# A change to a kernel

A Trainium2 kernel in Tile for eight cores. Each change is traced through the code before it is run; then its result is given, and at the end why.

## The inputs

From the reference program:

~~~python
kernel_name = 'mk_sandwich_d2_jaxref_r8_72d48a'
~~~

The reference program's inputs, by name, type and shape, before any split over the cores:

~~~text
L0_attn_x: bfloat16 [8, 512, 128]
L0_attn_ln1_w: bfloat16 [6, 128]
L0_attn_ln1_b: bfloat16 [6, 128]
L0_attn_wq: bfloat16 [6, 128, 128]
L0_attn_wk: bfloat16 [6, 128, 128]
L0_attn_wv: bfloat16 [6, 128, 128]
L0_attn_wo: bfloat16 [6, 128, 128]
L0_attn_bo: bfloat16 [6, 128]
L0_attn_ln2_w: bfloat16 [6, 128]
L0_attn_ln2_b: bfloat16 [6, 128]
L0_attn_w1: bfloat16 [6, 128, 512]
L0_attn_w2: bfloat16 [6, 512, 128]
L0_ffn_W_fc: bfloat16 [512, 128]
L0_ffn_W_proj: bfloat16 [128, 512]
L1_attn_Win: bfloat16 [128, 128]
L1_attn_bin_: bfloat16 [128]
L1_attn_A_log: bfloat16 [128, 64]
L1_attn_B: bfloat16 [128, 64]
L1_attn_C: bfloat16 [128, 64]
L1_attn_Dp: bfloat16 [128]
L1_attn_dt: bfloat16 [128]
L1_attn_Wout: bfloat16 [128, 128]
L1_attn_bout: bfloat16 [128]
L1_ffn_W_r: bfloat16 [128, 128]
L1_ffn_W_k: bfloat16 [128, 128]
L1_ffn_W_v: bfloat16 [128, 128]
L1_ffn_mu_r: bfloat16 [128]
L1_ffn_mu_k: bfloat16 [128]
~~~

## The kernel

This version passes the check below. Parts that the changes do not touch are left out, as marked.

~~~python
import math
import numpy as np
import ml_dtypes
import concourse.bass as bass
import concourse.tile as tile
from concourse import mybir
F = mybir.ActivationFunctionType
A = mybir.AluOpType
AX = mybir.AxisListType
BF = mybir.dt.bfloat16
# ... lines 11 to 16 stand in the diff
def input_shard_spec():
    return {
        "L0_attn_x": (SH, None, None),
        "L1_attn_A_log": (SH, None),
        "L1_attn_B": (SH, None),
        "L1_attn_C": (SH, None),
        "L1_attn_Dp": (SH,),
        "L1_attn_dt": (SH,),
    }
def _spike_thresholds():
    def count(y):
        m, c = 0.0, 0
        for _ in range(5):
# ... lines 30 to 33 left out
    for k in range(1, 6):
        lo, hi = 0.0, 4.0
        for _ in range(80):
            mid = 0.5 * (lo + hi)
            lo, hi = (lo, mid) if count(mid) >= k else (mid, hi)
        th.append(hi)
    return th
def _consts():
# ... lines 42 to 45 left out
    small = np.concatenate([eye, cen, blk, 0.5 * cen, np.kron(np.eye(8), np.ones((16, 1)))], axis=1).astype(bf)
# ... lines 47 to 51 left out
    fwd = np.stack([np.cos(ang), np.sin(ang)], axis=1).reshape(128, 2 * 4 * 512).astype(bf)
# ... lines 53 to 55 left out
    inv = (np.stack([np.cos(ang2), np.sin(ang2)], axis=1) / 512).reshape(128, 2 * 4 * 512).astype(bf)
    return small, fwd, inv
def kernel(tc, ins, outs):
# ... lines 59 to 64 left out
    H2 = range(2)
    with (
        tc.sbuf_pool(name="cst", bufs=1) as cst,
        tc.sbuf_pool(name="wrk", bufs=2) as wrk,
        tc.psum_pool(name="ps", bufs=1) as ps,
        nc.allow_low_precision(reason="bf16 branches"),
        nc.allow_non_contiguous_dma("weights"),
    ):
        V, S, G, T = nc.vector, nc.scalar, nc.gpsimd, nc.tensor
        def mm(out, lhsT, rhs, start=True, stop=True, **k):
            return T.matmul(out, lhsT, rhs, start=start, stop=stop, skip_group_check=True, **k)
        def bank(name, dt=F32, w=512):
            return ps.tile([128, w], dt, name=name, tag="w", bufs=5)
        def bgbank(name, dt=F32, w=512):
            return ps.tile([128, w], dt, name=name, tag="bg", bufs=1)
        def flat(ap):
            return ap.rearrange("p a b -> p (a b)")
# ... lines 82 to 84 left out
        x0 = cst.tile([128, 4, 128], BF, name="x0")
# ... lines 86 to 88 left out
        I, C, BLK, CH, HB = small[:, 0:128], small[:, 128:256], small[:, 256:384], small[:, 384:512], small[:, 512:520]
        rowsA = cst.tile([12, 128], BF, name="rowsA")
        rowsB = cst.tile([22, 128], BF, name="rowsB")
        wqkv = cst.tile([128, 6, 3, 128], BF, name="wqkv")
        wo2 = cst.tile([128, 6, 5, 128], BF, name="wo2")
        w1 = cst.tile([128, 6, 512], BF, name="w1")
# ... lines 95 to 113 left out
        binr = cst.tile([1, 128], BF, name="binr")
        D(binr[:], ins["L1_attn_bin_"][:].unsqueeze(0))
        dpr = cst.tile([1, 16], BF, name="dpr")
        D(dpr[:], ins["L1_attn_Dp"][:].unsqueeze(0))
        ssm = cst.tile([8, 3, 2, 64], BF, name="ssm")
# ... lines 119 to 122 left out
        fcw = cst.tile([128, 4, 128], BF, name="fcw")
        D(fcw[:], ins["L0_ffn_W_fc"].rearrange("(b f) c -> f b c", b=4))
        pjw = cst.tile([128, 512], BF, name="pjw")
        D(pjw[:], ins["L0_ffn_W_proj"][:, :])
        sq5 = cst.tile([128, 5, 128], BF, name="sq5")
        for k, n in enumerate(("L1_attn_Win", "L1_attn_Wout", "L1_ffn_W_r", "L1_ffn_W_k", "L1_ffn_W_v")):
            D(sq5[:, k], ins[n][:, :])
        fwd = cst.tile([128, 2, 4, 512], BF, name="fwd")
        D(fwd[:].rearrange("p a b c -> p (a b c)"), fwd_d[:, :])
# ... lines 132 to 137 left out
        eps = const("eps", 1e-5)
        eps25 = const("eps25", 25e-5)
        eps4 = const("eps4", 4e-5)
        oc = const("oc", 1.0 / 128, BF)
        o1 = const("o1", 1.0, BF, 128)
        nth = cst.tile([128, 5], F32, name="nth")
        for k in range(5):
            V.memset(nth[:, k:k + 1], -float(TH[k]))
        bs = cst.tile([128, 4, 6], F32, name="bs")
# ... lines 147 to 150 left out
        for h in H2:
            sl = slice(2 * h, 2 * h + 2)
            for t in (2 * h, 2 * h + 1):
                V.bn_stats(bs[:, t, :], x0[:, t, :])
            for t in (2 * h, 2 * h + 1):
                V.bn_aggr(mv[:, t, :], bs[:, t, :])
            S.activation(lv0[:, sl], mv[:, sl, 1], F.Ln, bias=eps[:, 0:1])
            S.activation(rs0[:, sl], lv0[:, sl], F.Exp, scale=-0.5)
        Ir = cst.tile([128, 128], F32R, name="Ir")
        V.tensor_copy(Ir[:], I)
        for t in range(4):
            V.tensor_scalar(h0[:, t, :], x0[:, t, :], mv[:, t, 0:1], rs0[:, t:t + 1], op0=A.subtract, op1=A.mult)
        Z = [ps.tile([128, 512], F32, name=f"Z{h}", tag="Z", bufs=2) for h in H2]
        def enter():
            for h in H2:
                for t in range(2):
                    mm(Z[h][:, t * 128:t * 128 + 128], h0[:, 2 * h + t, :], Ir[:], start=t == 0)
        enter()
        ZA = [z[:, 0:256] for z in Z]
        def columns(rows, n, name):
            p = bgbank(name + "_p", BF, 1024)
            T.transpose(p[:, 0:n], rows[:], I[0:n, 0:n])
            v = cst.tile([128, n], F32, name=name)
            V.tensor_copy(v[:], p[:, 0:n])
            b = cst.tile([128, n], BF, name=name + "b")
            V.tensor_copy(b[:], p[:, 0:n])
            return v, b
        vA, vAb = columns(rowsA, 12, "vA")
        last = [None]
# ... lines 180 to 243 stand in the diff
                while k >= 1:
                    dst = tr[:, :, at:at + k]
# ... lines 246 to 295 stand in the diff
                    kT = bank("kT")
                    mm(kT[:, 0:256], wf[:, 1, :], xs[h])
                    V.tensor_reduce(km[:, h:h + 1], kT[:, 0:256], axis=AX.X, op=A.max, negate=True)
                V.tensor_tensor(km[:, 2:3], km[:, 0:1], km[:, 1:2], op=A.min)
# ... lines 300 to 521 stand in the diff
                    hp = bank("hp2")
                    mm(hp[:, 0:256], fcT[:, b * 128:b * 128 + 128], z)
# ... lines 524 to 530 stand in the diff
            for h in H2:
                for b in range(4):
                    mm(yp[h][:, 0:256], pjT[:, b * 128:b * 128 + 128], h2s[h][b][:], start=b == 0, stop=b == 3)
            for k in range(5):
                for h in H2:
                    sk = wrk.tile([128, 256], BF, name="sk", tag=f"sk{h}", bufs=3)
                    if h == 0:
                        V.tensor_scalar(sk[:], yp[h][:, 0:256], float(TH[k]), None, op0=A.is_gt)
# ... lines 539 to 549 stand in the diff
                for t in range(2):
                    mm(up[:, t * 128:t * 128 + 128], z[:, t * 128:t * 128 + 128], winT, start=t == 0)
                V.tensor_tensor(u[:, 2 * h:2 * h + 2], up[:, 0:256].rearrange("p (a b) -> p a b", a=2), binb[:].unsqueeze(1).to_broadcast([128, 2, 128]), op=A.add)
            ufs = [bank("uf") for g in H2]
            for g in H2:
                for fb in range(2):
                    for cs in range(2):
                        at = (2 * fb + cs) * 128
                        for t in range(4):
                            f0 = (2 * g + fb) * 128
                            mm(ufs[g][:, at:at + 128], fwd[:, cs, t, f0:f0 + 128], u[:, t, :], start=t == 0 and fb == 0 and cs == 0)
            yts = [bank("yt") for h in H2]
            for g in H2:
                p = ufs[g]
                us = wrk.tile([128, 2, 2, 128], BF, name="us")
                S.activation(us[:].rearrange("p a b c -> p (a b c)"), p[:], F.Copy)
                pa = wrk.tile([128, 2, 2, 128], BF, name="pa")
                pb = wrk.tile([128, 2, 2, 128], BF, name="pb")
                V.tensor_tensor(pa[:], us[:], KRR[:, 2 * g:2 * g + 2], op=A.mult)
                V.tensor_tensor(pb[:], us[:], KII[:, 2 * g:2 * g + 2], op=A.mult)
                yr = wrk.tile([128, 2, 128], BF, name="yr")
                yi = wrk.tile([128, 2, 128], BF, name="yi")
                V.tensor_tensor(yr[:], pa[:, :, 0], pb[:, :, 1], op=A.subtract)
                V.tensor_tensor(yi[:], pa[:, :, 1], pb[:, :, 0], op=A.add)
                for cs, y in ((0, yr), (1, yi)):
# ... lines 575 to 591 stand in the diff
            (ra, rb), (ka, kb) = mixes
            bsb, rps, ovs, st = [None, None], [None, None], [None, None], [None, None]
            for h in (1, 0):
                fo = bgbank("fo")
                for t in range(2):
                    dst = fo[:, t * 128:t * 128 + 128]
                    mm(dst, I, x0[:, 2 * h + t, :], start=t == 0)
                    for tk in (t1, t2, t3):
                        mm(dst, tk[h][:, t * 128:t * 128 + 128], Ir[:], start=False)
                b_ = wrk.tile([128, 256], F32, name="bsb", tag=f"bsb{h}")
                S.activation(b_[:], fo[:, 0:256], F.Copy)
                bsb[h] = b_
            for h in (1, 0):
                rp, kp = bank("rp"), bank("kp")
# ... lines 606 to 618 left out
                S.activation(kr[:], kp[:, 0:256], F.Relu)
                V.tensor_tensor(k2[:], kr[:], kr[:], op=A.mult)
                rg = wrk.tile([128, 256], F32, name="rg", tag=f"rg{h}")
                last[0] = S.activation(rg[:], rp[:, 0:256], F.Tanh, scale=0.5)
                vv = bank("vv")
                for t in range(2):
                    mm(vv[:, t * 128:t * 128 + 128], k2[:, t * 128:t * 128 + 128], wvT, start=t == 0)
                ov = wrk.tile([128, 2, 128], F32, name="ov", tag=f"ov{h}")
                V.scalar_tensor_tensor(flat(ov[:]), rg[:], 1.0, vv[:, 0:256], op0=A.add, op1=A.mult)
                ovs[h] = ov
            table("natural_log_exp_and_others")
            for h in (1, 0):
# ... lines 631 to 638 left out
                S.activation(l_[:], m2[:, :, 1], F.Ln, bias=eps4[:, 0:1])
                r_ = wrk.tile([128, 2], F32, name="r4", tag=f"r4{h}")
                S.activation(r_[:], l_[:], F.Exp, scale=-0.5)
                t4 = wrk.tile([128, 2, 128], F32, name="t4", tag=f"t4{h}")
                for t in range(2):
                    V.tensor_scalar(t4[:, t, :], ov[:, t, :], m2[:, t, 0:1], r_[:, t:t + 1], op0=A.subtract, op1=A.mult)
                V.tensor_tensor(mine[h][:], flat(t4[:]), bsb[h][:], op=A.add)
# ... lines 646 to 654 left out
        with tc.collective(replica_groups=GROUP, shared_outs=[every[1][:], every[0][:]], sems=2) as cc:
            n_ = [cc.remote_dma_broadcast_einops(every[h][:], mine[h][:], remote_sem=cc.sems[h], repeat="R p f -> S p R f") for h in (1, 0)]
# ... lines 657 to 660 left out
~~~

## The check

Each version is built for the chip and then run in the instruction-level simulator with its race detector on. The run must end, and the outputs must be finite and agree with the reference within bounds. A version can fail by a data race, a semaphore race, a deadlock, NaN or inf, wrong values, a read of memory that it has not written, or a refusal by the build. The simulator fills memory that was never written with NaN and refuses most reads of bytes that still belong to an earlier tile. Tile gives a tile its slot at its first write; tiles of one tag take their slots in the order in which the code first writes them, while other ready work may be reordered; a deadlock over slots is found when the kernel is built.

## Change 1, to the kernel above

~~~diff
--- before.py
+++ after.py
@@ -11,6 +11,7 @@
 F32 = mybir.dt.float32
 F32R = mybir.dt.float32r
 DEPTH = 6
+FILLS = (4, 2, 2)
 NLIM, QLIM = 70.0, 12.0
 GROUP = [list(range(8))]
 SH = ("core_a", "core_b", "hbm")
@@ -180,64 +181,64 @@
         def table(name):
             ld = S.preload_act_table_set(name)
             tc.add_manual_dep(ld.ins, last[0].ins.name, mybir.DependencyInfo(mybir.DependencyClass.NoSync, mybir.DependencyReason.DATA))
-        def ln(h, src, cb=None, out=None, fine=False, e=eps):
-            cp = wrk.tile([128, 256], F32 if fine else BF, name="cp", tag=f"cp{h}{fine}")
-            sq = wrk.tile([128, 256], BF, name="sq", tag=f"sq{h}")
-            def copy():
+        def fill(n):
+            if n:
+                spare = bank("spare")
+                for _ in range(n):
+                    mm(spare[:, 0:128], I, C)
+        def lns(srcs, cb=None, outs_=(None, None), fine=False, e=eps, slot=lambda n: None, fills=(0, 0, 0)):
+            cp, sq, r, lv, rs, res = [], [], [], [], [], []
+            for h in H2:
+                sq.append(wrk.tile([128, 256], BF, name="sq", tag=f"sq{h}"))
+                S.activation(sq[h][:], srcs[h], F.Square, bias=0.0 if cb is None else cb)
+            for h in H2:
+                cp.append(wrk.tile([128, 256], F32 if fine else BF, name="cp", tag=f"cp{h}{fine}"))
                 if cb is None:
-                    V.tensor_copy(cp[:], src)
+                    V.tensor_copy(cp[h][:], srcs[h])
                 else:
-                    V.tensor_scalar(cp[:], src, cb, None, op0=A.add)
-            if True:
-                S.activation(sq[:], src, F.Square, bias=0.0 if cb is None else cb)
-                copy()
-            else:
-                copy()
-                V.tensor_tensor(sq[:], cp[:], cp[:], op=A.mult)
-            r = bank("lnr")
-            for t in range(2):
-                mm(r[:, 256 + t:257 + t], sq[:, t * 128:t * 128 + 128], oc[:])
-            spare = bank("spare")
-            for _ in range(6):
-                mm(spare[:, 0:128], I, sq[:, 0:128])
-            lv = wrk.tile([128, 2], F32, name="lv", tag=f"lv{h}")
-            S.activation(lv[:], r[:, 256:258], F.Ln, bias=e[:, 0:1])
-            rs = wrk.tile([128, 2], F32R if fine else BF, name="rs", tag=f"rs{h}{fine}")
-            last[0] = S.activation(rs[:], lv[:], F.Exp, scale=-0.5)
-            for t in range(2):
-                mm(r[:, t * 128:t * 128 + 128], rs[:, t:t + 1].to_broadcast([128, 128]), Ir[:] if fine else I)
-            if out is None:
-                out = wrk.tile([128, 256], F32R if fine else BF, name="xn", tag=f"xn{h}{fine}")[:]
-            a, b = cp[:], r[:, 0:256]
-            if len(out.shape) == 3:
-                a, b = (v.rearrange("p (a b) -> p a b", a=2) for v in (a, b))
-            V.tensor_tensor(out, a, b, op=A.mult)
-            return out
+                    V.tensor_scalar(cp[h][:], srcs[h], cb, None, op0=A.add)
+            slot("p")
+            slot("d")
+            for h in H2:
+                fill(fills[h])
+                r.append(bank("lnr"))
+                for t in range(2):
+                    mm(r[h][:, 256 + t:257 + t], sq[h][:, t * 128:t * 128 + 128], oc[:])
+            fill(fills[2])
+            for h in H2:
+                lv.append(wrk.tile([128, 2], F32, name="lv", tag=f"lv{h}"))
+                S.activation(lv[h][:], r[h][:, 256:258], F.Ln, bias=e[:, 0:1])
+                rs.append(wrk.tile([128, 2], F32R if fine else BF, name="rs", tag=f"rs{h}{fine}"))
+                last[0] = S.activation(rs[h][:], lv[h][:], F.Exp, scale=-0.5)
+            slot("a")
+            for h in H2:
+                for t in range(2):
+                    mm(r[h][:, t * 128:t * 128 + 128], rs[h][:, t:t + 1].to_broadcast([128, 128]), Ir[:] if fine else I)
+                o = outs_[h]
+                if o is None:
+                    o = wrk.tile([128, 256], F32R if fine else BF, name="xn", tag=f"xn{h}{fine}")[:]
+                a, b = cp[h][:], r[h][:, 0:256]
+                if len(o.shape) == 3:
+                    a, b = (v.rearrange("p (a b) -> p a b", a=2) for v in (a, b))
+                V.tensor_tensor(o, a, b, op=A.mult)
+                res.append(o)
+            return res
         If = cst.tile([128, 128], F32, name="If")
         G.tensor_copy(If[:], I)
-        bqs = cst.tile([128, 6, 4], F32, name="bqs")
-        def prep_a(i):
-            wf = cst.tile([128, 3, 128], BF, name=f"wf{i}")
+        bqs = cst.tile([128, 6, 2], F32, name="bqs")
+        P = [{} for _ in range(DEPTH)]
+        def prep_pool(i):
+            d = P[i]
             E = V if i == 0 else G
-            E.tensor_scalar(flat(wf[:]), flat(wqkv[:, i]), vA[:, i:i + 1], 1.0, op0=A.mult, op1=A.mult)
-            pb = bgbank("pq")
-            mm(pb[:, 0:1], wqkv[:, i, 0, :], vAb[:, 6 + i:7 + i])
-            mm(pb[:, 1:2], wqkv[:, i, 2, :], vAb[:, 6 + i:7 + i])
-            sqw = wrk.tile([128, 256], BF, name="sqw")
-            G.tensor_tensor(sqw[:], flat(wf[:])[:, 0:256], flat(wf[:])[:, 0:256], op=A.mult)
-            bq = bqs[:, i, :]
-            V.tensor_copy(bq[:, 0:2], pb[:, 0:2])
-            return dict(wf=wf, bq=bq, sqw=sqw)
-        def prep_b(i, d, cb):
-            E = V if i == 0 else G
-            l2w, l2b, bo = vBs[0][:, i:i + 1], vBs[1][:, 6 + i:7 + i], vBs[1][:, 12 + i:13 + i]
+            l2w = vBs[0][:, i:i + 1]
+            if i:
+                prep_wf(i)
             woc = cst.tile([128, 5, 128], BF, name=f"woc{i}")
             smm = wrk.tile([128, 5], F32, name="smm")
             if i == 0:
                 sm = wrk.tile([128, 5], F32, name="sm")
                 V.tensor_reduce(sm[:], wo2[:, i], axis=AX.X, op=A.add)
                 V.tensor_scalar(smm[:], sm[:], 1.0 / 128, None, op0=A.mult)
-                V.tensor_tensor(woc[:], wo2[:, i], smm[:].unsqueeze(2).to_broadcast([128, 5, 128]), op=A.subtract)
             else:
                 tr = wrk.tile([128, 5, 128], F32, name="tr")
                 src, k, at = wo2[:, i], 64, 0
@@ -246,50 +247,72 @@
                     G.tensor_tensor(dst, src[:, :, 0:k], src[:, :, k:2 * k], op=A.add)
                     src, at, k = dst, at + k, k // 2
                 G.tensor_scalar(smm[:].unsqueeze(2), src, 1.0 / 128, 1.0, op0=A.mult, op1=A.mult)
-                G.tensor_tensor(woc[:], wo2[:, i], smm[:].unsqueeze(2).to_broadcast([128, 5, 128]), op=A.subtract)
+            E.tensor_tensor(woc[:], wo2[:, i], smm[:].unsqueeze(2).to_broadcast([128, 5, 128]), op=A.subtract)
             w1f = cst.tile([128, 512], BF, name=f"w1f{i}")
             E.tensor_scalar(w1f[:], w1[:, i], l2w, 0.99, op0=A.mult, op1=A.mult)
-            pb = bgbank("pb")
-            for k in range(2):
-                mm(pb[:, 10 + k:11 + k], d["sqw"][:, k * 128:k * 128 + 128], o1[:, 0:1])
-            V.tensor_copy(d["bq"][:, 2:4], pb[:, 10:12])
+            d.update(woc=woc, w1f=w1f)
+        def prep_wf(i):
+            wf = cst.tile([128, 3, 128], BF, name=f"wf{i}")
+            (V if i == 0 else G).tensor_scalar(flat(wf[:]), flat(wqkv[:, i]), vA[:, i:i + 1], 1.0, op0=A.mult, op1=A.mult)
+            P[i]["wf"] = wf
+        def u1(i):
+            pb = P[i]["pb"] = bank("pq")
+            for k, w in enumerate((0, 2)):
+                mm(pb[:, k:k + 1], wqkv[:, i, w, :], vAb[:, 6 + i:7 + i], start=k == 0)
             for b in range(4):
-                mm(pb[:, b:b + 1], w1[:, i, b * 128:b * 128 + 128], l2b)
+                mm(pb[:, 2 + b:3 + b], w1[:, i, b * 128:b * 128 + 128], vBs[1][:, 6 + i:7 + i], start=False)
+        def u2(i):
+            pb = P[i].pop("pb")
+            V.tensor_copy(bqs[:, i], pb[:, 0:2])
             b1 = cst.tile([128, 4], F32, name=f"b1{i}")
-            V.tensor_scalar(b1[:], pb[:, 0:4], 0.99, None, op0=A.mult)
-            bb = wrk.tile([128, 5], BF, name="bb")
-            V.tensor_copy(bb[:, 0:4], pb[:, 0:4])
-            V.tensor_copy(bb[:, 4:5], d["bq"][:, 1:2])
-            mm(pb[:, 8:9], woc[:, 0, :], bb[:, 4:5], stop=False)
-            mm(pb[:, 8:9], C, bo, start=False)
+            V.tensor_scalar(b1[:], pb[:, 2:6], 0.99, None, op0=A.mult)
+            bb = cst.tile([128, 5], BF, name=f"bb{i}")
+            V.tensor_copy(bb[:], pb[:, 1:6])
+            P[i].update(bq=bqs[:, i], b1=b1, bb=bb)
+        def u3(i):
+            pl, bb, woc = P["bg"], P[i]["bb"], P[i]["woc"]
+            mm(pl[:, 256:257], woc[:, 0, :], bb[:, 0:1], start=i == 1)
+            mm(pl[:, 256:257], C, vBs[1][:, 12 + i:13 + i], start=False)
             for b in range(4):
-                mm(pb[:, 9:10], woc[:, 1 + b, :], bb[:, b:b + 1], start=b == 0, stop=b == 3)
+                mm(pl[:, 257:258], woc[:, 1 + b, :], bb[:, 1 + b:2 + b], start=False)
+        def u4(i):
+            pl = P["bg"]
             cbs = cst.tile([128, 2], F32, name=f"cbs{i}")
-            if cb is None:
-                V.tensor_copy(cbs[:, 0:1], pb[:, 8:9])
+            if i == 0:
+                V.tensor_copy(cbs[:, 0:1], pl[:, 256:257])
             else:
-                V.tensor_tensor(cbs[:, 0:1], pb[:, 8:9], cb, op=A.add)
-            V.scalar_tensor_tensor(cbs[:, 1:2], pb[:, 9:10], 0.01, cbs[:, 0:1], op0=A.mult, op1=A.add)
-            pt = bgbank("pt", BF, 1024)
+                V.tensor_tensor(cbs[:, 0:1], pl[:, 256:257], P[i - 1]["cf"], op=A.add)
+            V.scalar_tensor_tensor(cbs[:, 1:2], pl[:, 257:258], 0.01, cbs[:, 0:1], op0=A.mult, op1=A.add)
+            P[i].update(ca=cbs[:, 0:1], cf=cbs[:, 1:2])
+        def u5(i):
+            pt = P[i]["pt"] = bgbank("pt", BF, 1024)
             for b in range(4):
                 T.transpose(pt[:, b * 128:b * 128 + 128], w1[:, i, b * 128:b * 128 + 128], I)
-            w1t = wrk.tile([128, 512], BF, name="w1t")
-            S.activation(w1t[:], pt[:, 0:512], F.Copy)
-            pl = bgbank("pl")
+        def u6(i):
+            w1t = P[i]["w1t"] = cst.tile([128, 512], BF, name=f"w1t{i}")
+            S.activation(w1t[:], P[i].pop("pt")[:, 0:512], F.Copy)
+        def u7(i):
             for b in range(4):
-                mm(pl[:, 0:128], w1t[:, b * 128:b * 128 + 128], woc[:, 1 + b, :], start=b == 0, stop=b == 3)
-            lin = cst.tile([128, 128], BF, name=f"lin{i}")
-            V.tensor_scalar(lin[:], pl[:, 0:128], l2w, 0.01, op0=A.mult, op1=A.mult)
-            d.update(w1f=w1f, woc=woc, b1=b1, lin=lin, ca=cbs[:, 0:1], cf=cbs[:, 1:2])
-        P = [prep_a(0)]
+                mm(P["bg"][:, 0:128], P[i]["w1t"][:, b * 128:b * 128 + 128], P[i]["woc"][:, 1 + b, :], start=b == 0)
+        def u8(i):
+            lin = P[i]["lin"] = cst.tile([128, 128], BF, name=f"lin{i}")
+            V.tensor_scalar(lin[:], P["bg"][:, 0:128], vBs[0][:, i:i + 1], 0.01, op0=A.mult, op1=A.mult)
+        P = dict(enumerate(P))
+        prep_wf(0)
         vs = [cst.tile([128, 2, 128], BF, name=f"vs{h}") for h in H2]
         vBs = []
-        def layer(i, safe=False, between=None):
+        plan = {}
+        def layer(i, safe=False, fills=FILLS):
+            def at(where):
+                def go(eng=""):
+                    if not safe:
+                        for f in plan.pop((i, where + eng), ()):
+                            f()
+                return go
             d = P[i]
             wf = d["wf"]
             cb = P[i - 1]["cf"] if i else None
-            kq, vp, ek, eq = [], [], [], []
-            xs = [ln(h, ZA[h], cb) for h in H2]
+            xs = lns(ZA, cb, slot=at("ln1"), fills=fills)
             if safe:
                 km = wrk.tile([128, 3], F32, name="km")
                 for h in H2:
@@ -300,222 +323,309 @@
                 dk = wrk.tile([128, 128], BF, name="dk")
                 V.tensor_scalar(dk[:], I, km[:, 2:3], None, op0=A.mult)
                 dq = wrk.tile([128, 128], BF, name="dq")
-                V.tensor_scalar(dq[:], I, d["bq"][:, 0:1], None, op0=A.mult)
-            for h in H2:
-                x = xs[h]
-                q, v = bank("kq"), bank("vp")
-                kq.append(q), vp.append(v)
-                e1 = wrk.tile([128, 256], BF, name="eq", tag=f"eq{h}")
-                e2 = wrk.tile([128, 256], BF, name="ek", tag=f"ek{h}")
-                eq.append(e1), ek.append(e2)
-                def qside():
-                    mm(q[:, 256:512], wf[:, 0, :], x, start=h == 0)
+                V.tensor_scalar(dq[:], I, bqs[:, i, 0:1], None, op0=A.mult)
+            kq, vp, ek, eq = [], [], [], []
+            for h in H2:
+                kq.append(bank("kq"))
+                vp.append(bank("vp"))
+                eq.append(wrk.tile([128, 256], BF, name="eq", tag=f"eq{h}"))
+                ek.append(wrk.tile([128, 256], BF, name="ek", tag=f"ek{h}"))
+                q, x = kq[h], xs[h]
+                mm(q[:, 256:512], wf[:, 0, :], x)
+                for t in range(2):
+                    mm(q[:, t * 128:t * 128 + 128], x[:, t * 128:t * 128 + 128], wf[:, 1, :], start=False)
                     if safe:
-                        qt = bank("qt")
-                        for t in range(2):
-                            mm(qt[:, t * 128:t * 128 + 128], x[:, t * 128:t * 128 + 128], wf[:, 0, :], start=t == 0)
-                            mm(qt[:, t * 128:t * 128 + 128], o1[:], dq[:], start=False)
-                        nm = wrk.tile([128, 16], F32, name="nm")
-                        V.tensor_reduce(nm[:], qt[:, 0:256].rearrange("p (a b) -> p a b", b=16), axis=AX.X, op=A.max, negate=True)
-                        nme = wrk.tile([128, 16, 16], BF, name="nme")
-                        V.tensor_copy(nme[:], nm[:].unsqueeze(2).to_broadcast([128, 16, 16]))
-                        for t in range(2):
-                            mm(q[:, 256 + t * 128:384 + t * 128], flat(nme[:, 8 * t:8 * t + 8, :]), I, start=False)
-                    return lambda: S.activation(e1[:], q[:, 256:512], F.Exp, bias=d["bq"][:, 0:1])
-                def kside():
+                        mm(q[:, t * 128:t * 128 + 128], o1[:], dk[:], start=False)
+                if safe:
+                    qt = bank("qt")
                     for t in range(2):
-                        mm(q[:, t * 128:t * 128 + 128], x[:, t * 128:t * 128 + 128], wf[:, 1, :], start=h == 1 and t == 0)
-                        if safe:
-                            mm(q[:, t * 128:t * 128 + 128], o1[:], dk[:], start=False)
-                    return lambda: S.activation(e2[:], q[:, 0:256], F.Exp)
-                order = (qside, kside) if h == 0 else (kside, qside)
-                acts = [f() for f in order]
-                for a in acts:
-                    a()
-                for t in range(2):
-                    mm(v[:, t * 128:t * 128 + 128], x[:, t * 128:t * 128 + 128], wf[:, 2, :], start=t == 0)
-                V.tensor_copy(flat(vs[h][:]), v[:, 0:256])
-            if between is not None:
-                between()
+                        mm(qt[:, t * 128:t * 128 + 128], x[:, t * 128:t * 128 + 128], wf[:, 0, :], start=t == 0)
+                        mm(qt[:, t * 128:t * 128 + 128], o1[:], dq[:], start=False)
+                    nm = wrk.tile([128, 16], F32, name="nm")
+                    V.tensor_reduce(nm[:], qt[:, 0:256].rearrange("p (a b) -> p a b", b=16), axis=AX.X, op=A.max, negate=True)
+                    nme = wrk.tile([128, 16, 16], BF, name="nme")
+                    V.tensor_copy(nme[:], nm[:].unsqueeze(2).to_broadcast([128, 16, 16]))
+                    for t in range(2):
+                        mm(q[:, 256 + t * 128:384 + t * 128], flat(nme[:, 8 * t:8 * t + 8, :]), I, start=False)
+                for t in range(2):
+                    mm(vp[h][:, t * 128:t * 128 + 128], x[:, t * 128:t * 128 + 128], wf[:, 2, :], start=t == 0)
+            at("mid")("d")
+            for h in H2:
+                S.activation(eq[h][:], kq[h][:, 256:512], F.Exp, bias=bqs[:, i, 0:1])
+                S.activation(ek[h][:], kq[h][:, 0:256], F.Exp)
+                V.tensor_copy(flat(vs[h][:]), vp[h][:, 0:256])
+            def sums(h):
+                for t in range(2):
+                    mm(vp[h][:, 256 + 8 * t:264 + 8 * t], eq[h][:, t * 128:t * 128 + 128], HB, start=t == 0)
+            def spread(h):
+                for t in range(2):
+                    mm(vp[h][:, t * 128:t * 128 + 128], flat(x_[h][:, 8 * t:8 * t + 8, :]), I, start=False)
             cx = bank("cx")
-            for h in H2:
+            def context(h):
                 for t in range(2):
                     mm(cx[:, 0:128], vs[h][:, t, :], ek[h][:, t * 128:t * 128 + 128], start=h == 0 and t == 0)
-            for h in H2:
                 for t in range(2):
                     mm(cx[:, 128:129], ek[h][:, t * 128:t * 128 + 128], o1[:, 0:1], start=False)
+            sums(0)
+            at("mid")("p")
+            context(0)
+            sums(1)
+            context(1)
+            x_ = []
+            for h in H2:
+                r_ = wrk.tile([128, 16], F32, name="rq", tag=f"rq{h}")
+                V.reciprocal(r_[:], vp[h][:, 256:272])
+                x_.append(wrk.tile([128, 16, 16], BF, name="rse", tag=f"rse{h}"))
+                V.tensor_copy(x_[h][:], r_[:].unsqueeze(2).to_broadcast([128, 16, 16]))
             cm = wrk.tile([128, 128], BF, name="cm")
             V.tensor_tensor(cm[:], cx[:, 0:128], BLK, op=A.mult)
             rk = wrk.tile([128, 1], F32, name="rk")
             V.reciprocal(rk[:], cx[:, 128:129])
+            spread(0)
+            spread(1)
             mm(cx[:, 256:384], cm[:], d["woc"][:, 0, :], start=False)
             M = wrk.tile([128, 128], BF, name="M")
-            V.tensor_scalar(M[:], cx[:, 256:384], rk[:, 0:1], 1.0, op0=A.mult, op1=A.mult)
-            for h in H2:
-                for t in range(2):
-                    mm(vp[h][:, 256 + 8 * t:264 + 8 * t], eq[h][:, t * 128:t * 128 + 128], HB, start=t == 0)
-                r_ = wrk.tile([128, 16], F32, name="rq", tag=f"rq{h}")
-                V.reciprocal(r_[:], vp[h][:, 256:272])
-                x_ = wrk.tile([128, 16, 16], BF, name="rse", tag=f"rse{h}")
-                V.tensor_copy(x_[:], r_[:].unsqueeze(2).to_broadcast([128, 16, 16]))
-                for t in range(2):
-                    mm(vp[h][:, t * 128:t * 128 + 128], flat(x_[:, 8 * t:8 * t + 8, :]), I, start=False)
+            S.activation(M[:], cx[:, 256:384], F.Copy, scale=rk[:, 0:1])
+            for h in H2:
                 n_ = wrk.tile([128, 256], BF, name="qn", tag=f"qn{h}")
                 V.tensor_tensor(n_[:], eq[h][:], vp[h][:, 0:256], op=A.mult)
                 mm(ZA[h], M[:], n_[:], start=False)
-            xs = [ln(h, ZA[h], d["ca"]) for h in H2]
-            for h in H2:
-                x = xs[h]
-                hss = []
-                for b in range(4):
-                    hp = bank("hp")
-                    mm(hp[:, 0:256], d["w1f"][:, b * 128:b * 128 + 128], x)
-                    hs = wrk.tile([128, 256], BF, name="hs", tag=f"hs{h}", bufs=4)
-                    if b == 1 or (b == 3 and h == 0):
-                        V.tensor_scalar(hs[:], hp[:, 0:256], d["b1"][:, b:b + 1], 0.0, op0=A.add, op1=A.max)
-                    else:
-                        S.activation(hs[:], hp[:, 0:256], F.Relu, bias=d["b1"][:, b:b + 1])
-                    hss.append(hs)
-                mm(ZA[h], d["lin"][:], x, start=False)
-                for b in range(4):
-                    mm(ZA[h], d["woc"][:, 1 + b, :], hss[b][:], start=False)
-        def first():
-            vBs.extend(columns(rowsB, 22, "vB"))
-            prep_b(0, P[0], None)
-        def late():
-            def transposed(src, n, name, dt=BF):
-                p = bgbank(name + "_p", BF, 1024)
+            xs = lns(ZA, d["ca"], slot=at("ln2"), fills=fills)
+            hss = [[], []]
+            def hidden(h, b):
+                hp = bank("hp")
+                mm(hp[:, 0:256], d["w1f"][:, b * 128:b * 128 + 128], xs[h])
+                hs = wrk.tile([128, 256], BF, name="hs", tag=f"hs{h}", bufs=4)
+                if b % 2:
+                    V.tensor_scalar(hs[:], hp[:, 0:256], d["b1"][:, b:b + 1], 0.0, op0=A.add, op1=A.max)
+                else:
+                    S.activation(hs[:], hp[:, 0:256], F.Relu, bias=d["b1"][:, b:b + 1])
+                hss[h].append(hs)
+            def back(h, bs):
+                for b in bs:
+                    mm(ZA[h], d["woc"][:, 1 + b, :], hss[h][b][:], start=False)
+            for b in range(4):
+                hidden(0, b)
+            hidden(1, 0)
+            hidden(1, 1)
+            hidden(1, 2)
+            mm(ZA[0], d["lin"][:], xs[0], start=False)
+            hidden(1, 3)
+            back(0, range(4))
+            mm(ZA[1], d["lin"][:], xs[1], start=False)
+            back(1, range(4))
+            at("end")("p")
+        R = {}
+        def flip(src, n, name, dt=BF):
+            def pe():
+                p = R[name + "p"] = bank(name + "_p", BF, 1024)
                 for k in range(n):
                     T.transpose(p[:, k * 128:k * 128 + 128], src(k), I)
-                o = cst.tile([128, n * 128], dt, name=name)
-                S.activation(o[:], p[:, 0:n * 128], F.Copy)
-                return o
-            fcT = transposed(lambda k: fcw[:, k, :], 4, "fcT", F32R)
-            pjT = transposed(lambda k: pjw[:, k * 128:k * 128 + 128], 4, "pjT", F32R)
-            s4 = transposed(lambda k: sq5[:, (0, 2, 3, 4)[k], :], 4, "s4")
-            winT, wrT, wkT, wvT = (s4[:, k * 128:k * 128 + 128] for k in range(4))
-            po = bgbank("po")
-            mm(po[:, 0:128], sq5[:, 1, :], C)
-            mm(po[:, 128:129], C, vBs[1][:, 18:19], start=False)
-            mm(po[:, 256:384], o1[0:1, :], binr[:], start=False)
-            woutT = cst.tile([128, 128], BF, name="woutT")
-            V.tensor_copy(woutT[:], po[:, 0:128])
-            boutc = cst.tile([128, 1], F32, name="boutc")
-            V.tensor_copy(boutc[:], po[:, 128:129])
-            binb = cst.tile([128, 128], BF, name="binb")
-            V.tensor_copy(binb[:], po[:, 256:384])
-            mixes = []
-            for k, wt in ((19, wrT), (20, wkT)):
+            def act():
+                o = R[name] = cst.tile([128, n * 128], dt, name=name)
+                S.activation(o[:], R.pop(name + "p")[:, 0:n * 128], F.Copy)
+            return pe, act
+        def out_pe():
+            p = R["po"] = bank("po")
+            mm(p[:, 0:128], sq5[:, 1, :], C)
+            mm(p[:, 128:129], C, vBs[1][:, 18:19], start=False)
+            mm(p[:, 256:384], o1[0:1, :], binr[:], start=False)
+        def out_act():
+            p = R.pop("po")
+            for name, sl, w, dt in (("woutT", slice(0, 128), 128, BF), ("boutc", slice(128, 129), 1, F32), ("binb", slice(256, 384), 128, BF)):
+                R[name] = cst.tile([128, w], dt, name=name)
+                S.activation(R[name][:], p[:, sl], F.Copy)
+        def mix_pool():
+            R["mixes"] = []
+            for k, at in ((19, 1), (20, 2)):
+                wt = R["s4"][:, at * 128:at * 128 + 128]
                 a = cst.tile([128, 128], BF, name=f"mixa{k}")
-                V.tensor_scalar(a[:], wt, vBs[0][:, k:k + 1], None, op0=A.mult)
+                G.tensor_scalar(a[:], wt, vBs[0][:, k:k + 1], 1.0, op0=A.mult, op1=A.mult)
                 om = cst.tile([128, 1], F32, name=f"om{k}")
-                V.tensor_scalar(om[:], vBs[0][:, k:k + 1], -1.0, 1.0, op0=A.mult, op1=A.add)
+                G.tensor_scalar(om[:], vBs[0][:, k:k + 1], -1.0, 1.0, op0=A.mult, op1=A.add)
                 b = cst.tile([128, 128], BF, name=f"mixb{k}")
-                V.tensor_scalar(b[:], wt, om[:, 0:1], None, op0=A.mult)
-                mixes.append((a, b))
-            return fcT, pjT, winT, wvT, woutT, boutc, binb, mixes
-        def kgen():
-            a1 = cst.tile([8, 2, 64], F32, name="a1")
+                G.tensor_scalar(b[:], wt, om[:, 0:1], 1.0, op0=A.mult, op1=A.mult)
+                R["mixes"].append((a, b))
+        def k1_act():
+            a1 = R["a1"] = cst.tile([8, 2, 64], F32, name="a1")
             S.activation(a1[:], ssm[:, 0], F.Exp, scale=-1.0)
             dtb = dtt[:].unsqueeze(2).to_broadcast([8, 2, 64])
-            ld = cst.tile([8, 2, 2, 64], F32, name="ld")
-            V.tensor_tensor(ld[:, 0], a1[:], dtb, op=A.mult)
+            ld = R["ld"] = cst.tile([8, 2, 2, 64], F32, name="ld")
             cb = cst.tile([8, 2, 64], F32, name="cb")
-            V.tensor_tensor(cb[:], ssm[:, 1], ssm[:, 2], op=A.mult)
-            V.tensor_tensor(ld[:, 1], cb[:], dtb, op=A.mult)
-            lt_p = bgbank("lt_p")
+            G.tensor_tensor(cb[:], ssm[:, 1], ssm[:, 2], op=A.mult)
+            G.tensor_tensor(ld[:, 1], cb[:], dtb, op=A.mult)
+            G.tensor_tensor(ld[:, 0], a1[:], dtb, op=A.mult)
+            io = R["io"] = cst.tile([128, 128], F32, name="io")
+            G.iota(io[:], [[4, 128]], base=0, channel_multiplier=0, allow_small_or_imprecise_dtypes=True)
+            R["wq4"] = cst.tile([128, 8, 2, 4], F32R, name="wq4")
+            G.tensor_scalar(R["wq4"][:].rearrange("p a b c -> p (a b c)"), io[:, 0:64], 0.0, 1.0, op0=A.mult, op1=A.mult)
+            R["pwe"] = cst.tile([128, 8, 128], F32R, name="pwe")
+        def k2_pe():
+            p = R["ltp"] = bank("lt_p")
             for k in range(2):
-                T.transpose(lt_p[:, 8 * k:8 * k + 8], ld[:, k].rearrange("d h n -> d (h n)"), If[0:8, 0:8])
-            lt = cst.tile([128, 16], F32, name="lt")
-            V.tensor_copy(lt[:], lt_p[:, 0:16])
-            io = cst.tile([128, 128], F32, name="io")
-            G.iota(io[:], [[4, 128]], base=0, channel_multiplier=0, allow_small_or_imprecise_dtypes=True)
-            pw = cst.tile([128, 8, 128], F32, name="pw")
-            G.tensor_tensor(pw[:], lt[:, 0:8].unsqueeze(2).to_broadcast([128, 8, 128]), io[:].unsqueeze(1).to_broadcast([128, 8, 128]), op=A.mult)
-            pwe = cst.tile([128, 8, 128], F32R, name="pwe")
-            for k in range(4):
-                S.activation(pwe[:, 2 * k:2 * k + 2], pw[:, 2 * k:2 * k + 2], F.Exp, scale=-1.0)
-            wq4 = cst.tile([128, 8, 2, 4], F32R, name="wq4")
-            V.tensor_scalar(wq4[:].rearrange("p a b c -> p (a b c)"), io[:, 0:64], 0.0, None, op0=A.mult)
+                T.transpose(p[:, 8 * k:8 * k + 8], R["ld"][:, k].rearrange("d h n -> d (h n)"), If[0:8, 0:8])
+            mm(p[:, 16:32], o1[0:1, :], dpr[:], start=False)
+        def k3_dve():
+            lt = R["lt"] = cst.tile([128, 32], F32, name="lt")
+            V.tensor_copy(lt[:], R.pop("ltp")[:, 0:32])
+        def k4_act(ks):
+            def go():
+                if "lneg" not in R:
+                    R["lneg"] = cst.tile([128, 8], F32, name="lneg")
+                    G.tensor_scalar(R["lneg"][:], R["lt"][:, 0:8], -1.0, 1.0, op0=A.mult, op1=A.mult)
+                for k in ks:
+                    S.activation(R["pwe"][:, k], R["io"][:], F.Exp, scale=R["lneg"][:, k:k + 1])
+            return go
+        def k5_act():
             eq4 = cst.tile([128, 4, 8], F32, name="eq4")
             for q in range(4):
-                S.activation(eq4[:, q, :], lt[:, 0:8], F.Exp, scale=-float(q))
+                S.activation(eq4[:, q, :], R["lt"][:, 0:8], F.Exp, scale=-float(q))
             for hh in range(2):
                 sl = slice(64 * hh, 64 * hh + 64)
                 for q in range(4):
-                    V.tensor_tensor(wq4[sl, :, hh, q], eq4[sl, q, :], lt[sl, 8:16], op=A.mult)
-            kk_p = bgbank("kk_p")
+                    G.tensor_tensor(R["wq4"][sl, :, hh, q], eq4[sl, q, :], R["lt"][sl, 8:16], op=A.mult)
+        def k6_pe():
+            p = R["kkp"] = bank("kk_p")
             for dd in range(8):
-                mm(kk_p[:, dd * 8:dd * 8 + 8], pwe[:, dd, :], wq4[:, dd].rearrange("p a b -> p (a b)"))
-            kk = cst.tile([128, 4, 16], BF, name="kk")
-            V.tensor_copy(kk[:].rearrange("p q (h d) -> p d h q", h=2), kk_p[:, 0:64].rearrange("p (d h q) -> p d h q", h=2, q=4))
-            kf_p = bgbank("kf_p")
-            for cs in range(2):
+                mm(p[:, dd * 8:dd * 8 + 8], R["pwe"][:, dd, :], R["wq4"][:, dd].rearrange("p a b -> p (a b)"))
+        def k7_dve():
+            kk = R["kk"] = cst.tile([128, 4, 16], BF, name="kk")
+            V.tensor_copy(kk[:].rearrange("p q (h d) -> p d h q", h=2), R.pop("kkp")[:, 0:64].rearrange("p (d h q) -> p d h q", h=2, q=4))
+        kmine = cst.tile([128, 128], BF, name="kmine")
+        def k8_pe(cs):
+            def go():
+                p = R["kfp"] = bank("kf_p")
                 for fb in range(4):
-                    sl = slice((cs * 4 + fb) * 16, (cs * 4 + fb) * 16 + 16)
                     for q in range(4):
-                        mm(kf_p[:, sl], fwd[:, cs, q, fb * 128:fb * 128 + 128], kk[:, q, :], start=q == 0, stop=q == 3 and cs == 1)
-                    if cs == 0:
-                        mm(kf_p[:, sl], o1[0:1, :], dpr[:], start=False)
-            kmine = cst.tile([128, 128], BF, name="kmine")
-            V.tensor_copy(kmine[:], kf_p[:, 0:128])
-            kall = cst.tile([128, 8, 128], BF, name="kall")
+                        mm(p[:, fb * 16:fb * 16 + 16], fwd[:, cs, q, fb * 128:fb * 128 + 128], R["kk"][:, q, :], start=q == 0)
+            return go
+        def k9_dve(cs):
+            def go():
+                p = R.pop("kfp")
+                if cs:
+                    V.tensor_copy(kmine[:, 64:128], p[:, 0:64])
+                else:
+                    dp = R["lt"][:, 16:32].unsqueeze(1).to_broadcast([128, 4, 16])
+                    V.tensor_tensor(kmine[:, 0:64].rearrange("p (a b) -> p a b", a=4), p[:, 0:64].rearrange("p (a b) -> p a b", a=4), dp, op=A.add)
+            return go
+        kall = cst.tile([128, 8, 128], BF, name="kall")
+        def kshare():
             with tc.collective(replica_groups=GROUP, shared_outs=[kall[:]], sems=1) as cc:
                 (rk_,) = cc.sems
                 n_ = cc.remote_dma_broadcast_einops(kall[:], kmine[:], remote_sem=rk_, repeat="R p f -> S p R f")
                 cc.wait_inc(rk_, n_, acquire=[kall[:]])
-            kv = kall[:].rearrange("p r (s d) -> p s r d", s=8)
-            KRR = cst.tile([128, 4, 2, 128], BF, name="KRR")
-            KII = cst.tile([128, 4, 2, 128], BF, name="KII")
-            for cs in H2:
-                G.tensor_copy(KRR[:, :, cs, :].rearrange("p s (r d) -> p s r d", r=8), kv[:, 0:4])
-                G.tensor_copy(KII[:, :, cs, :].rearrange("p s (r d) -> p s r d", r=8), kv[:, 4:8])
-            xt_p = bgbank("xt_p", BF, 1024)
-            for t in range(4):
-                T.transpose(xt_p[:, t * 128:t * 128 + 128], x0[:, t, :], I)
-            x0T = cst.tile([128, 512], BF, name="x0T")
-            V.tensor_copy(x0T[:], xt_p[:, 0:512])
-            return KRR, KII, x0T
-        def guard():
-            g4 = cst.tile([128, 4], F32, name="g4")
-            gb = cst.tile([128, 6], F32, name="gb")
+        g4 = cst.tile([128, 4], F32, name="g4")
+        gi = cst.tile([1, 1], mybir.dt.int32, name="gi")
+        def g1_pool():
+            R["sqw"] = cst.tile([128, 6, 256], BF, name="sqw")
+            for i in range(DEPTH):
+                w = flat(P[i]["wf"][:])[:, 0:256]
+                G.tensor_tensor(R["sqw"][:, i], w, w, op=A.mult)
+            gb = R["gb"] = cst.tile([128, 6], F32, name="gb")
             G.tensor_tensor(gb[:], bqs[:, :, 0], bqs[:, :, 0], op=A.mult)
-            V.tensor_reduce(g4[:, 0:1], gb[:], axis=AX.X, op=A.max)
-            V.tensor_reduce(g4[:, 1:2], bqs[:, :, 2:4], axis=AX.XY, op=A.max)
-            V.tensor_scalar(g4[:, 2:3], g4[:, 0:1], 1.0 / QLIM**2, None, op0=A.mult)
-            V.scalar_tensor_tensor(g4[:, 3:4], g4[:, 1:2], 128.0 / NLIM**2, g4[:, 2:3], op0=A.mult, op1=A.max)
-            gp = bgbank("gp")
-            T.transpose(gp[0:1, 0:128], g4[:, 3:4], If[:])
-            g1 = cst.tile([1, 2], F32, name="g1")
-            V.tensor_reduce(g1[:, 0:1], gp[0:1, 0:128], axis=AX.X, op=A.max)
-            gi = cst.tile([1, 1], mybir.dt.int32, name="gi")
-            V.tensor_scalar(gi[:], g1[:, 0:1], 1.0, None, op0=A.is_gt)
-            return gi
-        for i in range(DEPTH):
-            layer(i, between=first if i == 0 else None)
-            if i + 1 < DEPTH:
-                P.append(prep_a(i + 1))
-                prep_b(i + 1, P[i + 1], P[i]["cf"])
-            if i == 1:
-                KRR, KII, x0T = kgen()
-            if i == 3:
-                fcT, pjT, winT, wvT, woutT, boutc, binb, mixes = late()
-            if i == 4:
-                gi = guard()
+            G.tensor_scalar(gb[:], gb[:], 1.0 / QLIM**2, 1.0, op0=A.mult, op1=A.mult)
+        def g2_pe():
+            p = R["gp"] = bank("gp")
+            for i in range(DEPTH):
+                for k in range(2):
+                    mm(p[:, 2 * i + k:2 * i + k + 1], R["sqw"][:, i, k * 128:k * 128 + 128], o1[:, 0:1], start=i == 0 and k == 0)
+        def g3_dve():
+            V.tensor_reduce(g4[:, 0:1], R["gb"][:], axis=AX.X, op=A.max)
+            V.tensor_reduce(g4[:, 1:2], R.pop("gp")[:, 0:12], axis=AX.X, op=A.max)
+            V.scalar_tensor_tensor(g4[:, 3:4], g4[:, 1:2], 128.0 / NLIM**2, g4[:, 0:1], op0=A.mult, op1=A.max)
+        def g4_pe():
+            T.transpose(P["bg"][0:1, 256:384], g4[:, 3:4], If[:])
+        def g5_dve():
+            g1 = cst.tile([1, 1], F32, name="g1")
+            V.tensor_reduce(g1[:], P["bg"][0:1, 256:384], axis=AX.X, op=A.max)
+            V.tensor_scalar(gi[:], g1[:], 1.0, None, op0=A.is_gt)
+        def bg():
+            P["bg"] = bgbank("pl")
+        def go(i, where, *fs):
+            plan.setdefault((i, where), []).extend(fs)
+        U = lambda f, i: (lambda: f(i))
+        for j in range(1, DEPTH):
+            go(j - 1, "ln1p", U(u1, j))
+            go(j - 1, "midd", U(u2, j))
+            go(j - 1, "endp", U(u5, j))
+            go(j, "ln1a", U(u6, j))
+        for j in range(DEPTH):
+            go(j, "midp", bg)
+            if j:
+                go(j, "midp", U(u7, j))
+            if j + 1 < DEPTH:
+                go(j, "midp", U(u3, j + 1))
+                go(j, "ln2d", U(u4, j + 1))
+            if j:
+                go(j, "ln2d", U(u8, j))
+        fl = [flip(lambda t: x0[:, t, :], 4, "x0T"), flip(lambda k: fcw[:, k, :], 4, "fcT", F32R),
+              flip(lambda k: pjw[:, k * 128:k * 128 + 128], 4, "pjT", F32R), flip(lambda k: sq5[:, (0, 2, 3, 4)[k], :], 4, "s4")]
+        for j, (pe, act) in enumerate(fl):
+            go(j + 1, "ln2p", pe)
+            go(j + 1, "ln2a", act)
+        go(4, "ln2a", mix_pool)
+        go(5, "ln2p", out_pe)
+        go(5, "ln2a", out_act)
+        go(0, "ln2a", k1_act)
+        go(1, "ln1p", k2_pe)
+        go(1, "midd", k3_dve)
+        go(2, "ln1a", k4_act((0, 1)))
+        go(2, "ln2a", k5_act)
+        go(3, "ln1a", k4_act((2, 3)))
+        go(4, "ln1a", k4_act((4, 5)))
+        go(3, "ln2a", k4_act((6, 7)))
+        go(4, "ln2p", k6_pe)
+        go(4, "ln2d", k7_dve)
+        go(5, "ln1p", k8_pe(0))
+        go(5, "midd", k9_dve(0))
+        go(4, "midd", g1_pool)
+        go(5, "ln1p", g2_pe)
+        go(5, "midd", g3_dve)
+        go(5, "midp", g4_pe)
+        go(5, "ln2d", g5_dve)
+        go(5, "ln2p", k8_pe(1))
+        go(5, "ln2d", k9_dve(1), kshare)
+        vBs.extend(columns(rowsB, 22, "vB"))
+        prep_pool(0)
+        u1(0)
+        u2(0)
+        u5(0)
+        u6(0)
+        bg()
+        u7(0)
+        u3(0)
+        u4(0)
+        u8(0)
+        for j in range(1, DEPTH):
+            prep_pool(j)
+        layer(0)
+        ENG = mybir.EngineType
+        with tc.manual_schedule(engines={ENG.PE, ENG.Activation, ENG.DVE}):
+            for i in range(1, DEPTH):
+                layer(i)
+        assert not plan, plan
         kept = {(k, h): cst.tile([128, 256], F32R, name=f"t{k}_{h}") for k in (1, 2, 3) for h in H2}
         mine = [cst.tile([128, 256], BF, name=f"mine{h}") for h in H2]
         def keep(k, h):
             return kept[k, h][:]
+        KRR = cst.tile([128, 4, 2, 128], BF, name="KRR")
+        KII = cst.tile([128, 4, 2, 128], BF, name="KII")
         def rest():
+            x0T, fcT, pjT, woutT, boutc, binb = (R[n] for n in ("x0T", "fcT", "pjT", "woutT", "boutc", "binb"))
+            winT, wvT, mixes = R["s4"][:, 0:128], R["s4"][:, 384:512], R["mixes"]
+            kv = kall[:].rearrange("p r (s d) -> p s r d", s=8)
+            for cs in H2:
+                G.tensor_copy(KRR[:, :, cs, :].rearrange("p s (r d) -> p s r d", r=8), kv[:, 0:4])
+                G.tensor_copy(KII[:, :, cs, :].rearrange("p s (r d) -> p s r d", r=8), kv[:, 4:8])
             t1, t2, t3, XA = [], [], [], []
-            for h in H2:
-                t1.append(ln(h, ZA[h], P[5]["cf"], keep(1, h), fine=True))
+            t1 = lns(ZA, P[5]["cf"], [keep(1, h) for h in H2], fine=True)
+            for h in H2:
                 x = Z[h][:, 256:512]
                 mm(x, C, x0T[:, h * 256:h * 256 + 256], stop=False)
                 mm(x, Ir[:], t1[h], start=False)
                 XA.append(x)
             h2s = [[], []]
-            zs = [ln(h, XA[h], fine=True) for h in H2]
+            zs = lns(XA, fine=True)
             for h in H2:
                 z = zs[h]
                 for b in range(4):
@@ -524,7 +634,7 @@
                     h2 = wrk.tile([128, 256], F32R, name="h2", tag=f"h2{h}", bufs=4)
                     hr = wrk.tile([128, 256], F32, name="hr", tag=f"hr{h}")
                     S.activation(hr[:], hp[:, 0:256], F.Relu)
-                    (G if b == 1 else V).tensor_tensor(h2[:], hr[:], hr[:], op=A.mult)
+                    V.tensor_tensor(h2[:], hr[:], hr[:], op=A.mult)
                     h2s[h].append(h2)
             yp = [bank("yp") for h in H2]
             cn = [bank("cnt") for h in H2]
@@ -539,11 +649,11 @@
                     else:
                         S.activation(sk[:], yp[h][:, 0:256], F.Sign, bias=nth[:, k:k + 1])
                     mm(cn[h][:, 0:256], (C, CH)[h], sk[:], start=k == 0, stop=k == 4)
-            for h in H2:
-                t2.append(ln(h, cn[h][:, 0:256], None, keep(2, h), e=eps25))
+            t2 = lns([c[:, 0:256] for c in cn], None, [keep(2, h) for h in H2], e=eps25)
+            for h in H2:
                 mm(XA[h], Ir[:], t2[h], start=False)
             u = wrk.tile([128, 4, 128], BF, name="u")
-            zs = [ln(h, XA[h]) for h in H2]
+            zs = lns(XA)
             for h in H2:
                 z = zs[h]
                 up = bank("up")
@@ -575,17 +685,19 @@
                     for h in H2:
                         for fb in range(2):
                             mm(yts[h][:, 0:256], y[:, fb, :], inv[:, cs, 2 * g + fb, h * 256:h * 256 + 256], start=g == 0 and cs == 0 and fb == 0)
+            ops = []
             for h in H2:
                 ys = wrk.tile([128, 256], BF, name="ys", tag=f"ys{h}")
                 S.activation(ys[:], yts[h][:, 0:256], F.Copy)
                 op_ = bank("op")
                 mm(op_[:, 0:256], woutT[:], ys[:])
-                t3.append(ln(h, op_[:, 0:256], boutc[:, 0:1], keep(3, h)))
+                ops.append(op_[:, 0:256])
+            t3 = lns(ops, boutc[:, 0:1], [keep(3, h) for h in H2])
+            for h in H2:
                 mm(XA[h], Ir[:], t3[h], start=False)
             z3 = wrk.tile([128, 4, 130], BF, name="z3")
             V.memset(z3[:, 3, 0:2], 0.0)
-            for h in H2:
-                ln(h, XA[h], None, z3[:, 2 * h:2 * h + 2, 2:130])
+            lns(XA, None, [z3[:, 2 * h:2 * h + 2, 2:130] for h in H2])
             table("exp_and_others")
             cur = lambda s: z3[:, s, 2:130]
             prv = lambda s: z3[:, s - 1, 2:130] if s else z3[:, 3, 1:129]
~~~

### Trace

**1. The hunks in order.**
- `FILLS` is added.
- `ln` becomes `lns`, which handles both halves together. It has slots "p", "d" and "a", and `fill` banks under tag "w".
- `prep_a`/`prep_b` become `prep_pool`, `prep_wf` and `u1`..`u8`. `bqs` shrinks to [128,6,2]. `w1t` and `bb` move into `cst`, and a shared `P["bg"]` bank appears.
- `layer` is reordered and calls `at(...)` for queued work.
- `late`, `kgen` and `guard` become closures stored in `plan`, with results in `R`.
- Layers 1 to 5 run under `tc.manual_schedule` for PE, Activation and DVE.
- `rest` uses `lns` over both halves, and `ops` holds two banks.

**2. Is every planned closure called, with its names bound?** The keys in use are ln1p, ln1a, midd, midp, ln2p, ln2d, ln2a and endp. `lns` calls p, d and a, and `layer` calls `at("mid")("d")`, `at("mid")("p")` and `at("end")("p")`. Layers run 0 to 5, with u5 at 0..4 and u6 at 1..5. `assert not plan` therefore holds. `P = dict(enumerate(P))` keeps the same inner dicts, so `P["bg"]` and `P[0]["wf"]` both work.

**3. Producers before readers.**
- Layer 1: `u1(1)`, `u2(1)`, `u3(1)`, `u4(1)` and `u5(1)` sit in layer 0, and `u6(1)` in layer 1 ln1a. `u7(1)` follows at midp and `u8(1)` at ln2d, before `d["lin"]` is read. `d["ca"]` comes from `u4(1)`, which reads `P[0]["cf"]`, set by the explicit `u4(0)`.
- Layer 5: `u4(5)` runs in layer 4, and `u8(5)` in layer 5.
- Kernel generation: `k1` at 0/ln2a makes `io`, `wq4` and `pwe`. `k2` and `k3` follow in layer 1. `k4` covers columns 0,1 (layer 2), 2,3 and 6,7 (layer 3) and 4,5 (4/ln1a). `k6` at 4/ln2p thus finds all eight. `k7` precedes `k8_pe(0)` in layer 5.
- `mix_pool` is appended after the s4 `act` under the same key, so `R["s4"]` exists.

**4. Written-bits in the `bg` bank.** In layers 1 to 5, `u7` begins with `start=b == 0`, which clears the whole bank. `u3` then writes column 256 with start False onto a clear bit, so it overwrites, and `C` adds. Column 257 overwrites at b=0 and adds afterwards. Layer 0 has no `u7`, but there i is 1, so `start=i == 1` does the clearing. The initial `u3(0)` follows `u7(0)`. Could layer 0, outside the manual block, swap two PE writes? They are writes to one bank of one tensor, and there Tile gives two TensorE instructions queue order; the PSUM page of the Trainium skill says matmuls start and complete in program order. In layer 5 `g4_pe` transposes into 256:384 after `u7(5)` is complete, and nothing accumulates there later.

**5. Written-bits elsewhere.**
- `kq`: the q product starts and clears the bank, then the k columns overwrite. In the safe path `dk` and `nme` add onto set bits.
- `vp`: columns 0:256 are copied to `vs`, then `sums` starts at 256 and clears the bank, so `spread` with start False overwrites 0:256. That is the intended value, and the copy precedes it in code.
- `cx`: context(0) starts once, column 128 first lands on a clear bit, and context(1) adds.
- `lt_p`: two fp32 transposes, then `mm(p[:, 16:32], ..., start=False)`. The transposes clear the bank as starting products, so 16:32 is overwritten with Dp.
- `g2_pe` starts only on column 0; the other eleven overwrite.
- `k8_pe` restarts for each fb, after the previous group is finished.

**6. Do five "w" slots suffice under fixed engine order?** Layer 1 is the crowded case. `pq` and `lt_p` are written at ln1p and read only at midd. During `lns` the live set is pq, lt_p, lnr0, a spare and lnr1, which is five; a spare has only PE writers, so it frees before the next. Then come kq0, vp0 and kq1, again five with pq and lt_p. vp1 is the sixth, and its first write stands in the code before `at("mid")("d")`. Does that lock?

The readers `V.tensor_copy(bqs[:, i], pb[:, 0:2])`, `bb` and `lt` are on DVE. DVE's preceding work is the two `V.tensor_tensor(o, a, b, op=A.mult)`, which need only PE products already issued. DVE can therefore read pq while PE stands at vp1; the slot frees and PE goes on. The fixed order binds each engine's queue, and no cycle runs through it. cx then needs lt_p or another slot: kq0, vp0, kq1, vp1 and cx make five, after `k3_dve`.

**7. The other layers.** Layer 5 has kf_p and gp in the same places, read by `k9_dve(0)` and `g3_dve`, so the argument repeats. Layers 2 to 4 carry one early bank, so five in all. ln2 of layer 5: `po` and `kf_p` plus lnr0, lnr1 and a spare is five, with kf_p read at ln2d and po at ln2a. The hidden banks drain one by one through ACT and DVE before `back`. In `rest`, `ops` holds two while lnr takes two.

**8. The single "bg" slot.** pt is written at endp and read by `u6` at ln1a. pl is first written at midp and last read at ln2d, before the next endp. Layer 5's `g5_dve` reads it at ln2d. All uses are serial, so this slot closes.

**9. Values.** The old `pb` columns map so: b1 from 2:6, bb[0] the v bias, bb[1:5] the w1 terms; `u3` uses `bb[:, 0:1]` with woc 0 and `1 + b` with the rest. `kmine` 0:64 is cs 0 with Dp added through `lt[:, 16:32]`, and 64:128 is cs 1, as before. `exp(-lt*io)` is now formed by the per-partition scale `lneg`. The guard folds `1/QLIM**2` into `gb` and takes its maximum over twelve columns, which is the same bound.

**10. Operands and space.** The new Pool instructions read SBUF only, among them `wf`, `io`, `lt`, `s4`, `bqs`. `S.activation(M[:], cx[:, 256:384], F.Copy, scale=rk[:, 0:1])` uses a per-partition scale, which the ScalarE page allows an ACTIVATE. `out_act` reads PSUM on ScalarE. SBUF growth is about 4 KiB for `w1t` and 2 KiB for `sqw`, while `pw` loses 4 KiB; no full total can be formed.

**11. The collective.** `kshare` follows `k9_dve(1)` in code, so both halves of `kmine` are written, and `acquire=[kall[:]]` precedes the copies into `KRR` and `KII` in `rest`. The lines calling `rest` and testing `gi` are left out.

**12. Weighing.** No producer is missing and no bank clears a live sum. The riskiest new access is the first write of vp1 in layers 1 and 5, where a sixth bank is wanted under a fixed PE order. It is closed by `V.tensor_copy(bqs[:, i], pb[:, 0:2])` and its neighbours in `u2`, or by `k9_dve(0)` in layer 5, on DVE, independent of that write. The forecast is a pass, with a slot deadlock as the main residual risk.

Verdict before the run: it passes the check (chance of passing: 70 in 100).

### Result

The version passed the check.

## Why change 1 passed

A near version read memory that it had not written, or went out of bounds:

~~~text
concourse.bass_interp.WorkerFailure: Worker process crashed during simulation: 1 (exit code 1), 2 (exit code 1), 3 (exit code 1), 4 (exit code 1), 5 (exit code 1), 6 (exit code 1), 7 (exit code 1), 8 (exit code 1)
Worker 1 raised RuntimeError: Attempt to read data for psum tensor pl_433 (id: 19) accessed memory that's potentially conflicting with
- pl_257 (line 80, id: 7)
(The other workers' errors are in this exception's `raised`, and on stderr.)
~~~

From that version to this one:

~~~diff
--- before.py
+++ after.py
@@ -272,5 +272,5 @@
         def u3(i):
             pl, bb, woc = P["bg"], P[i]["bb"], P[i]["woc"]
-            mm(pl[:, 256:257], woc[:, 0, :], bb[:, 0:1], start=False)
+            mm(pl[:, 256:257], woc[:, 0, :], bb[:, 0:1], start=i == 1)
             mm(pl[:, 256:257], C, vBs[1][:, 12 + i:13 + i], start=False)
             for b in range(4):
~~~

The weak place is the "bg" bank in layer 0. `go(j, "midp", bg)` requests a fresh `pl` tile there, but `u7` is queued only `if j:`. The tile's first write is therefore `u3(1)` into column 256. `start=i == 1` makes that matmul overwrite. The `C` product then adds, and column 257 lands on a cleared bit.

In layers 1 to 4 `u7` comes first under the same key and clears the bank with `start=b == 0`. The opening `u7(0)`, `u3(0)` pair does the same.

The near version differs only in `start=False` on that line, and its run stops on a read of `pl_433` conflicting with `pl_257`. The message names no instruction. Its ids fit the code: from the opening `pl` (`pl_257`, id 7), the PSUM tiles requested next are `pq`, three `spare`, two `lnr`, two `kq`, two `vp` and `cx`, and then layer 0's `pl`, the twelfth (`pl_433`, id 19). The opening tile is the one before it in the single "bg" slot. Since `i == 1` holds only in `u3(1)`, the changed line touches that call alone, so the read is its accumulation.

The deciding rule is on the PSUM page: a matmul without `first_mm` adds where the bit is set. The refusal over another tile's bytes comes from the message. On a chip, bits left by `u3(0)` in columns 256 and 257 would put the old sums into `cbs` (not run).

The trace in hindsight. No step that bears on the result is proved false; step 4 only puts a `u3` in layer 5 as well, where `if j + 1 < DEPTH:` queues none. Step 4 decided it: "Layer 0 has no `u7`, but there i is 1, so `start=i == 1` does the clearing", which is exactly the line the near version lacks. Step 12 nevertheless ranks `vp1` as riskiest. The pass settles the slot doubt of steps 6 and 7 for the build. Step 7 leaves out ln2 of layer 4, where the `s4` bank and `kk_p` are both live beside two `lnr` banks and a spare, five again. Step 5's "The transposes clear the bank as starting products" is a guess for the fp32 `lt_p`: the PSUM page states the clearing for 1- and 2-byte transposes, and the flag is not printed. Step 11 rests on left-out lines for the calls of `rest`.

To carry over. When several queued units share one PSUM tile, find the first matmul into each new tile for every layer, including layers where a unit is skipped, and check that it starts the group.
